# A change to a kernel

A Trainium2 kernel in raw Bass. Each change is traced through the code before it is run; then its result is given, and at the end why.

## The inputs

The reference program's inputs, by name, type and shape:

~~~text
L0_attn_x: float32 [8, 512, 256]
L0_attn_qw: float32 [256, 256]
L0_attn_qb: float32 [256]
L0_attn_kw: float32 [256, 256]
L0_attn_vw: float32 [256, 256]
L0_attn_vb: float32 [256]
L0_attn_ow: float32 [256, 256]
L0_attn_ob: float32 [256]
L0_attn_lna_w: float32 [256]
L0_attn_lnb_w: float32 [256]
L0_attn_lnc_w: float32 [16]
L0_attn_lnd_w: float32 [16]
L0_attn_lqw: float32 [16, 16]
L0_attn_lqb: float32 [16]
L0_attn_lkw: float32 [16, 16]
L0_attn_lkb: float32 [16]
L0_attn_lvw: float32 [16, 16]
L0_attn_lvb: float32 [16]
L0_ffn_router_weight: float32 [32, 256]
L0_ffn_router_bias: float32 [32]
L0_ffn_gate_w: float32 [32, 128, 256]
L0_ffn_up_w: float32 [32, 128, 256]
L0_ffn_down_w: float32 [32, 256, 128]
L0_ffn_shared_gate_w: float32 [256, 256]
L0_ffn_shared_up_w: float32 [256, 256]
L0_ffn_shared_down_w: float32 [256, 256]
~~~

## The kernel

This version passes the check below. Parts that the changes do not touch are left out, as marked.

~~~python
from contextlib import ExitStack
import numpy as np
import concourse.bass as bass
from concourse import mybir
F32 = mybir.dt.float32
BF16 = mybir.dt.bfloat16
I32 = mybir.dt.int32
U16 = mybir.dt.uint16
U32 = mybir.dt.uint32
ALU = mybir.AluOpType
ACT = mybir.ActivationFunctionType
AX = mybir.AxisListType
P = 128
BATCH, CTX, D = 8, 512, 256
HEADS, HD = 16, 16
ROWS = 16
TOKENS = BATCH * CTX
TT = TOKENS // P
REST = (CTX - ROWS) // ROWS
E, I, TOPK = 32, 128, 4
GROUPS, GSIZE, TOPG = 4, 8, 2
PAIRS = TOKENS * TOPK
KC = D // P
EPS = 1e-5
MASKED = -1e30
ITERATIONS = 3
DIFF_LIMIT, DIFF_FACTOR = 0.01, 0.1
ROUTE_SCALE = 2.5
SLOT_TILES = 160
assert (PAIRS + E * (P - 1)) // P <= SLOT_TILES
GROUPS_OF_TILES = [(1, 9), (9, 17), (17, 25), (25, 32)]
POOL_GROUP = 2
OUT_GROUPS = [(0, 1), (1, 9), (9, 17), (17, 25), (25, 29), (29, 32)]
LOADS = 8
CODE = 0x800
HOTS = 8
N_CONSTS = 27
STEPS = 12
WEIGHT_PARTS = 2 * TOPK + 2
SHARED_AT = [10, 11]
EXPERTS_AT = [s for s in range(STEPS) if s not in SHARED_AT]
NEXP = len(EXPERTS_AT)
BODIES = SLOT_TILES // NEXP
LATE = TT - BODIES
RING = 5
LAG = 3
EIDS = 12
assert LATE % 2 == 0 and NEXP == 2 * RING
ATT_STEPS = 4 + 6 * ITERATIONS - 1 + 3
LOGIT_STEPS = [4 + 6 * it + 2 for it in range(ITERATIONS)]
TILES_AT = [0, 0, 8, 8, 8, 7] + [0] * (ATT_STEPS - 6)
ROUTED_AT = 5
assert sum(TILES_AT) == TT - 1 and TILES_AT[ROUTED_AT]
ROOTS = [1, 1, GROUPS_OF_TILES[0], GROUPS_OF_TILES[1], HEADS, GROUPS_OF_TILES[2], GROUPS_OF_TILES[3],
         *[HEADS] * ITERATIONS, 1]
ROW_PARTS = [("lna", D), ("lnb", D), ("ob", D), ("lqb", HD), ("lkb", HD), ("lvb", HD), ("lnc", HD),
             ("lnd", HD), ("bias", E)]
ROW_AT = {}
for _name, _n in ROW_PARTS:
    ROW_AT[_name] = (sum(n for _, n in ROW_PARTS[:len(ROW_AT)]), _n)
ROW_LEN = sum(n for _, n in ROW_PARTS)
def wait_count(eng, sem, body, per_body, offset, loop_from=1):
    if isinstance(body, int):
        if body * per_body + offset > 0:
            eng.wait_ge(sem, body * per_body + offset)
    else:
        assert loop_from * per_body + offset > 0
        eng.wait_ge(sem, body * per_body + offset)
def late_loop(eng, parts, first):
    def turn_of(turn):
        for i in range(2):
            for part, offset in parts:
                if not isinstance(turn, int) or 0 <= 2 * turn + i + offset < LATE:
                    part(turn, i + offset)
    first()
    turn_of(0)
    turn_of(1)
    with eng.Fori(2, LATE // 2 - 1) as turn:
        turn_of(turn)
    for turn in range(LATE // 2 - 1, LATE // 2 + 2):
        turn_of(turn)
def build_program(nc, x, qkvo, gate_up, down, sh_gate_up, sh_down, router, rows, cols, local, out,
                  tokens_dram, pairs_dram):
    ctx = ExitStack()
    with ctx:
        def sb(name, shape, dt=F32):
            return ctx.enter_context(nc.sbuf_tensor(name, shape, dt))
        def sem(name):
            return ctx.enter_context(nc.semaphore(name))
        bank = [ctx.enter_context(nc.psum_tensor(f"bank{i}", [P, 512], F32)) for i in range(8)]
# ... lines 91 to 94 left out
        x_sb = sb("x_sb", [P, TT, D])
# ... lines 96 to 111 left out
        def row(name):
            a, n = ROW_AT[name]
            return row_sb[:, a:a + n]
        scratch = sb("scratch", [P, 4 * TOPK * D])
        def piece(k, n=1):
            return scratch[:, k * TT * E:(k + n) * TT * E]
        sc3 = piece(0).rearrange("p (t e) -> p t e", e=E)
        sel = piece(1)
        hot_b = piece(2, 2).bitcast(BF16).rearrange("p (k t e) -> p k t e", k=TOPK, e=E)
        load4 = gu_w[:, 0:2 * LOADS].rearrange("p (s e) c i -> p s (e c i)", s=LOADS
                                               ).rearrange("p s (k d) -> p s k d", k=TOPK)
        work = sb("work", [P, 3, TT * E])
        small = sb("small", [P, 7, TT * GROUPS])
        idxf = sb("idxf", [P, TT, TOPK])
        e_row = sb("e_row", [P, 8, E])
        code_u = sb("code_u", [P, TT * TOPK], U16)
        lower = sb("lower", [P, P], BF16)
        ones_b = sb("ones_b", [P, P], BF16)
        iota_b = sb("iota_b", [P, SLOT_TILES, HOTS], BF16)
        iota_e = sb("iota_e", [P, E])
        iota_g = sb("iota_g", [P, GROUPS])
        iota_p = sb("iota_p", [P, 2])
        ecol = sb("ecol", [P, 4])
        loopb = sb("loopb", [P, 22 * D])
        def lb(k, n=1):
            return loopb[:, k * D:(k + n) * D]
        xg = lb(0, RING).rearrange("p (r d) -> p r d", d=D)
# ... lines 139 to 147 left out
        late_up = lb(2, 2).rearrange("p (r n) -> p r n", r=2)
        late_h = lb(17, 2).rearrange("p (r n) -> p r n", r=2)
        late_hidT = lb(19, 2).rearrange("p (r m t) -> p r m t", r=2, m=2)
        late_out = [lb(4), lb(21)]
        hotr = lb(0, 4).bitcast(BF16).rearrange("p (b r h) -> p b r h", b=2, h=HOTS)
        hotj = lb(11, 5).bitcast(BF16).rearrange("p (b j h) -> p b j h", b=2, h=HOTS)
        top8 = dn_w[:, 18, :].rearrange("p (t j) -> p t j", j=8)
        idx8 = dn_w[:, 19, :].bitcast(U32).rearrange("p (t j) -> p t j", j=8)
        slots = lb(7, 4)
        slot_f = slots[:, 0:TT * TOPK].rearrange("p (t k) -> p t k", k=TOPK)
        slot_i = slots[:, P:4 * P].bitcast(I32).rearrange("p (m n) -> p m n", m=3)
        slot_b = slots[:, 4 * P:5 * P].bitcast(BF16).rearrange("p (m n) -> p m n", m=2)
        table_out = sb("table_out", [P, 1])
# ... lines 161 to 186 left out
        x_in = [sem(f"x_in{g}") for g in range(len(GROUPS_OF_TILES))]
# ... lines 188 to 190 left out
        consts_made = sem("consts_made")
        bias_added = sem("bias_added")
# ... lines 193 to 202 left out
        att_exp = sem("att_exp")
        dve_seq = sem("dve_seq")
        pool_seq = sem("pool_seq")
        scores_done = sem("scores_done")
        hot_ready = sem("hot_ready")
        counts_done = sem("counts_done")
        pairs_hot = sem("pairs_hot")
        pairs_used = sem("pairs_used")
        rows_hot = sem("rows_hot")
        codes_done = sem("codes_done")
        ecol_ready = sem("ecol_ready")
        eid_turned = sem("eid_turned")
        tables_ready = sem("tables_ready")
        gathered = [sem(f"gathered{k}") for k in range(RING)]
        scattered = [sem(f"scattered{k}") for k in range(NEXP)]
        shared_in = sem("shared_in")
# ... lines 219 to 244 left out
        tile_summed = sem("tile_summed")
        stored = sem("stored")
# ... lines 247 to 251 left out
        out_rest = out[:, ROWS:CTX, :].rearrange("b (q j) d -> b q (j d)", j=REST)
# ... lines 253 to 257 left out
        def _(sp):
            sp.dma_start(x_sb[:, 0, :], x[:, 0:ROWS, :]).then_inc(att_x_in, 16)
            sp.dma_start(row_sb[:, :], rows.to_broadcast([P, ROW_LEN])).then_inc(small_in, 16)
            sp.dma_start(rt_w[:, :, :], router).then_inc(small_in, 16)
            for g, (a, b) in enumerate(GROUPS_OF_TILES):
                sp.dma_start(x_sb[:, a:b, :].rearrange("p j d -> p (j d)"),
                             x_rest[:, :, (a - 1) * D:(b - 1) * D]).then_inc(x_in[g], 16)
            for n, t in enumerate(tile_order):
                if n == TT - 1:
                    for m in range(4):
                        e = slice(8 * m, 8 * m + 8)
                        sp.dma_start(gu_w[:, e], gate_up[:, e]).then_inc(expert_w_in, 16)
                    sp.dma_start(sgu_w[:, :, :, :], sh_gate_up).then_inc(expert_w_in, 16)
                    sp.dma_start(sdn_w[:, :, :], sh_down).then_inc(expert_w_in, 16)
                sp.wait_ge(xn_ready, n + 1)
                sp.dma_start(tok_tiles[:, t, :], xn[:, n % 4, :]).then_inc(tok_stored[n % 4], 16)
            sp.wait_ge(hot_ready, 2)
            for m in range(4):
                e = slice(8 * m, 8 * m + 8)
                sp.dma_start(dn_w[:, e], down[:, e]).then_inc(expert_w_in, 16)
            for s in range(4):
                sp.wait_ge(tok_stored[s], 16 * (TT // 4))
            sp.wait_ge(tables_ready, 1)
            sp.dma_start(xs[:, 0, :], tok_tiles[:, 0, :]).then_inc(shared_in, 16)
            sp.wait_ge(weights_made, 1)
            sp.dma_start(late_x[:, :, :].rearrange("p t d -> p (t d)"),
                         tok_tiles[:, TT - LATE:TT, :].rearrange("p t d -> p (t d)")).then_inc(late_in, 16)
            with sp.Fori(1, BODIES) as body:
                sp.wait_ge(x_turned, body * STEPS)
                sp.dma_start(xs[:, 0, :], tok_tiles[:, bass.ds(body, 1), :].rearrange("p a d -> p (a d)")
                             ).then_inc(shared_in, 16)
            for k in range(NEXP):
                sp.wait_ge(scattered[k], 16 * BODIES)
            for t in range(TT):
                if t >= LOADS:
                    sp.wait_ge(tile_summed, t - LOADS + 1)
                sp.dma_start(load4[:, t % LOADS].rearrange("p k d -> p (k d)"), pair_tiles[:, t, :]
                             ).then_inc(pairs_in[t % LOADS], 16)
        @block.gpsimd
        def _(pool):
            made = [0]
            def const(ins):
                made[0] += 1
                ins.then_inc(consts_made, 1)
                pool.wait_ge(consts_made, made[0])
            const(pool.memset(half[:, :], -0.5))
            const(pool.memset(ident[:, :], 0.0))
            const(pool.affine_select(ident[:, :], ident[:, :], [[-1, P]], ALU.not_equal, 1.0, base=0,
                                     channel_multiplier=1))
            rstds = [0]
            def inverse_root(what):
                rstds[0] += 1
                pool.wait_ge(var_ready, rstds[0])
                if what == HEADS:
                    pool.tensor_tensor(hst[:, 3, :], hst[:, 2, :], half[:, 0:HEADS], ALU.pow).then_inc(rstd_ready, 1)
                else:
                    a, b = (0, 1) if what == 1 else what
                    pool.tensor_tensor(rstd[:, a:b], var_e[:, a:b], half[:, a:b], ALU.pow).then_inc(rstd_ready, 1)
# ... lines 316 to 325 left out
            for g in range(4):
                q = batch_mask[32 * g:32 * g + 32]
                const(pool.affine_select(q[:, 0, :], q[:, 0, :], [[0, ROWS]], ALU.is_ge, MASKED, base=ROWS - 1,
                                         channel_multiplier=-1))
                const(pool.affine_select(q[:, 1, :], q[:, 1, :], [[0, ROWS]], ALU.is_ge, MASKED, base=-ROWS,
                                         channel_multiplier=1))
            inverse_root(ROOTS[1])
            const(pool.iota(iota_b[:, :, :], [[1, SLOT_TILES], [0, HOTS]], base=0, channel_multiplier=0,
                            allow_small_or_imprecise_dtypes=True))
            const(pool.iota(iota_e[:, :], [[1, E]], base=0, channel_multiplier=0,
                            allow_small_or_imprecise_dtypes=True))
            const(pool.iota(iota_g[:, :], [[1, GROUPS]], base=0, channel_multiplier=0,
                            allow_small_or_imprecise_dtypes=True))
# ... lines 339 to 342 left out
            const(pool.affine_select(lower[:, :], ones_b[:, :], [[1, P]], ALU.is_gt, 0.0, base=0,
                                     channel_multiplier=-1))
            const(pool.memset(tok_at[:, SLOT_TILES:], 0))
            assert made[0] == N_CONSTS
            for what in ROOTS[2:]:
                inverse_root(what)
                if what == GROUPS_OF_TILES[0]:
                    a, b = GROUPS_OF_TILES[POOL_GROUP]
                    pool.wait_ge(small_in, 32)
                    pool.wait_ge(x_in[POOL_GROUP], 16)
                    pool.tensor_tensor(x_sb[:, a:b, :], x_sb[:, a:b, :],
                                       row("ob").unsqueeze(1).to_broadcast([P, b - a, D]),
                                       ALU.add).then_inc(bias_added, 1)
            for s in range(4):
                pool.wait_ge(tok_stored[s], 16 * (TT // 4))
            pool.wait_ge(tables_ready, 1)
            def gather(k, index):
                pool.indirect_dma_start(out=xg[:, k, :], out_offset=None, in_=tokens_dram,
                                        in_offset=bass.IndirectOffsetOnAxis(ap=index, axis=0)
                                        ).then_inc(gathered[k], 16)
            for k in range(RING):
                gather(k, tok_at[:, k:k + 1])
            def wait_before_dma(sem_, body, per_body, offset):
                wait_count(pool, sem_, body, per_body, offset)
                if not isinstance(body, int):
                    pool.sem_inc(pool_seq, 1)
            def scatter(body, u):
                back, column = divmod(u, NEXP)
                if column % RING == 0:
                    wait_before_dma(pairs_staged, body, 2, 2 * back + column // RING + 1)
                wait_before_dma(y_ready, body, STEPS, back * STEPS + EXPERTS_AT[column] + 1)
                pool.indirect_dma_start(out=pairs_dram,
                                        out_offset=bass.IndirectOffsetOnAxis(ap=stage_s[:, column:column + 1], axis=0),
                                        in_=yb[column], in_offset=None, bounds_check=PAIRS - 1,
                                        oob_is_err=False).then_inc(scattered[column], 16)
            def body_of(body, first, last):
                for u, step in enumerate(EXPERTS_AT):
                    k = u % RING
                    if k == 0:
                        wait_before_dma(tokens_staged, body, 2, 1 + u // RING)
                    if not (last and u >= NEXP - RING):
                        wait_before_dma(x_turned, body, STEPS, step + 1)
                        gather(k, stage_g[:, u:u + 1])
                    if not (first and u < LAG):
                        scatter(body, u - LAG)
# ... lines 388 to 391 left out
            for u in range(NEXP - LAG, NEXP):
                scatter(BODIES - 1, u)
            def late_input(turn, i):
                wait_count(pool, late_turned, turn, 2, i - 1, 2)
                src = late_x[:, 2 * turn + i, :] if isinstance(turn, int) else (
                    late_x[:, bass.ds(turn * 2 + i, 1), :].rearrange("p a d -> p (a d)"))
                pool.tensor_copy(xs[:, i % 2, :], src).then_inc(late_ready, 1)
            def late_gating(turn, i):
                wait_count(pool, late_gated, turn, 2, i + 1, 2)
                wait_count(pool, late_hturned, turn, 2, i - 1, 2)
                pool.tensor_tensor(late_h[:, i % 2], late_silu[:, i % 2], late_up[:, i % 2], ALU.mult
                                   ).then_inc(late_hid, 1)
            def late_add(turn, i):
                wait_count(pool, late_y, turn, 2, i + 1, 2)
                if isinstance(turn, int):
                    xt = x_sb[:, TT - LATE + 2 * turn + i, :]
                else:
                    xt = x_sb[:, bass.ds(turn * 2 + (TT - LATE + i), 1), :].rearrange("p a d -> p (a d)")
                pool.tensor_tensor(xt, xt, late_out[i % 2], ALU.add).then_inc(late_added, 1)
            pool.wait_ge(late_in, 16)
            pool.wait_ge(x_turned, BODIES * STEPS)
            late_loop(pool, [(late_gating, 0), (late_add, -3), (late_input, 2)], first=lambda: (
                late_input(0, 0), late_input(0, 1)))
        @block.scalar
        def _(act):
            act.dma_start(w4[:, :, :, :], qkvo).then_inc(attw_in, 16)
            act.dma_start(col_sb[:, :], cols).then_inc(attw_in, 16)
            act.dma_start(local_sb[:, :, :], local).then_inc(attw_in, 16)
            def normalise(n, t):
                if n >= 4:
                    act.wait_ge(tok_stored[n % 4], 16 * (n // 4))
                    act.wait_ge(xn_turned, n - 3)
                act.activation(xn[:, n % 4, :], x_sb[:, t, :], ACT.Identity, bias=shift[:, t:t + 1],
                               scale=rstd[:, t:t + 1]).then_inc(xn_ready, 1)
            def keep_turned(n):
                act.wait_ge(xn_turned, n + 1)
                if n >= 2:
                    act.wait_ge(logits_done, n - 1)
                act.activation(xnT[:, n % 2], turn_ps[n % 2], ACT.Copy).then_inc(xnT_ready, 1)
            def scores(a, b):
                for h in range(2):
                    lo, hi = max(a, 16 * h), min(b, 16 * h + 16)
                    if lo < hi:
                        act.activation(sc3[:, lo:hi, :], logit_ps[h][:, (lo - 16 * h) * E:(hi - 16 * h) * E]
                                       .rearrange("p (t e) -> p t e", e=E), ACT.Sigmoid).then_inc(scores_done, 1)
            def load_table(function):
                act.activation(table_out[:, :], half[:, 0:1], function)
            act.wait_ge(consts_made, 1)
            n = exps = 0
            for step, tiles in enumerate(TILES_AT):
# ... lines 442 to 455 left out
                if step in LOGIT_STEPS:
                    act.wait_ge(att_exp, 2 * exps + 1)
                    act.activation(prob, prob, ACT.Exp, scale=float(HD) ** -0.5).then_inc(att_exp, 1)
                    exps += 1
                if step + 1 in LOGIT_STEPS:
# ... lines 461 to 467 left out
            load_table(ACT.Sigmoid)
            act.wait_ge(norm_ready, len(GROUPS_OF_TILES) + 1)
            normalise(n, 0)
            keep_turned(n)
            act.wait_ge(logits_done, TT)
            scores(0, 1)
            load_table(ACT.Silu)
            def keep_x(body, step):
                wait_count(act, x_turned, body, STEPS, step + 1)
                wait_count(act, gu_done, body, STEPS, step - 1)
                act.activation(xT[:, step % 2], turn_ps[step % 2], ACT.Copy).then_inc(xT_ready, 1)
            def gate(body, step):
                wait_count(act, gu_done, body, STEPS, step + 1)
                wait_count(act, hid_ready, body, STEPS, step - 1)
                act.activation(silu[:, step % 2], bank[2 + step % 2][:, 0:I], ACT.Silu).then_inc(silu_done, 1)
            def stage_tokens(body, h):
                for k in range(RING):
                    wait_count(act, gathered[k], body, 16 * 2, 16 * h if not isinstance(body, int) or body else 0)
                at, first = h * RING, body * NEXP + h * RING
                act.activation(stage_g[:, at:at + RING], tok_at[:, bass.ds(first + RING, RING)], ACT.Copy
                               ).then_inc(tokens_staged, 1)
            def stage_pairs(body, h):
                for k in range(RING):
                    wait_count(act, scattered[h * RING + k], body, 16, 0)
                at, first = h * RING, body * NEXP + h * RING
                act.activation(stage_s[:, at:at + RING], pair_at[:, bass.ds(first, RING)], ACT.Copy
                               ).then_inc(pairs_staged, 1)
            def body_of(body, last):
                for step in range(STEPS):
                    gate(body, step)
                    if not (last and step + 2 >= STEPS):
                        keep_x(body, step + 2)
                    if step in (0, RING):
                        stage_pairs(body, step // RING)
                    if step == RING - 3 and not (isinstance(body, int) and body == 0):
                        stage_tokens(body, 1)
                    if step == NEXP - 3 and not last:
                        stage_tokens(body + 1, 0)
# ... lines 506 to 514 left out
            def late_keep_x(turn, i):
                wait_count(act, late_turned, turn, 2, i + 1, 2)
                wait_count(act, late_gu, turn, 2, i - 1, 2)
                act.activation(xT[:, i % 2], turn_ps[i % 2], ACT.Copy).then_inc(late_xT, 1)
            def late_gate(turn, i):
                wait_count(act, late_gu, turn, 2, i + 1, 2)
                wait_count(act, late_hid, turn, 2, i - 1, 2)
                gu = bank[2 + i % 2][:, :].rearrange("p (m k i) -> p m k i", m=2, k=2)
                act.activation(late_silu[:, i % 2].rearrange("p (m i) -> p m i", m=2), gu[:, :, 0, :], ACT.Silu)
                act.activation(late_up[:, i % 2].rearrange("p (m i) -> p m i", m=2), gu[:, :, 1, :], ACT.Copy
                               ).then_inc(late_gated, 1)
            def late_keep_hid(turn, i):
                wait_count(act, late_hturned, turn, 2, i + 1, 2)
                wait_count(act, late_down, turn, 2, i - 1, 2)
                act.activation(late_hidT[:, i % 2].rearrange("p m t -> p (m t)"), bank[4 + i % 2][:, 0:2 * P], ACT.Copy
                               ).then_inc(late_hT, 1)
            def late_keep_y(turn, i):
                wait_count(act, late_down, turn, 2, i + 1, 2)
                wait_count(act, late_added, turn, 2, i - 1, 2)
                act.activation(late_out[i % 2], bank[6 + i % 2][:, 0:D], ACT.Copy).then_inc(late_y, 1)
            act.wait_ge(gu_done, BODIES * STEPS)
            late_loop(act, [(late_gate, 0), (late_keep_x, 1), (late_keep_hid, -1), (late_keep_y, -2)],
                      first=lambda: late_keep_x(0, 0))
            for g, (a, b) in enumerate(OUT_GROUPS):
                act.wait_ge(tile_summed, b)
                if g == 0:
                    act.dma_start(out[:, 0:ROWS, :], x_sb[:, 0, :]).then_inc(stored, 16)
                else:
                    act.dma_start(out_rest[:, :, (a - 1) * D:(b - 1) * D],
                                  x_sb[:, a:b, :].rearrange("p j d -> p (j d)")).then_inc(stored, 16)
            act.wait_ge(stored, 16 * len(OUT_GROUPS))
        @block.tensor
        def _(pe):
            pe.wait_ge(consts_made, 3)
            pe.wait_ge(small_in, 32)
            def turn(n):
                pe.wait_ge(xn_ready, n + 1)
                if n >= 2:
                    pe.wait_ge(xnT_ready, n - 1)
                for c in range(KC):
                    ins = pe.transpose(turn_ps[n % 2][:, c, :], xn[:, n % 4, c * P:(c + 1) * P], ident[:, :])
                ins.then_inc(xn_turned, 1)
            def logits(n, t):
                pe.wait_ge(xnT_ready, n + 1)
                o = logit_ps[t // 16][:, (t % 16) * E:(t % 16 + 1) * E]
                for c in range(KC):
                    ins = pe.matmul(o, xnT[:, n % 2, c, :], rt_w[:, c, :], start=(c == 0), stop=(c == KC - 1),
                                    skip_group_check=True)
                ins.then_inc(logits_done, 1)
            step, turned = [0], [0]
            def after_dve():
                for _ in range(TILES_AT[step[0]]):
                    n = turned[0]
                    turn(n)
                    if n:
                        logits(n - 1, tile_order[n - 1])
                    turned[0] += 1
                if step[0] == ROUTED_AT:
                    logits(TT - 2, tile_order[TT - 2])
                step[0] += 1
                pe.wait_ge(att_ready, step[0])
# ... lines 576 to 656 left out
                                            start=(k == 0), stop=(k == TOPK - 1), skip_group_check=True)
            ins.then_inc(counts_done, 1)
            turns = TT * TOPK // (2 * HOTS)
            def codes(i, first=False, last=False):
                for b in range(2):
                    pe.wait_ge(pairs_hot, i * 2 + b + 1)
                    for h in range(HOTS):
                        ins = pe.matmul(bank[0][:, 0:SLOT_TILES], hotr[:, b, :, h], hotj[:, b, :, h],
                                        start=(first and b == h == 0), stop=(last and b == 1 and h == HOTS - 1))
                    ins.then_inc(pairs_used, 1)
            codes(0, first=True)
            with pe.Fori(1, turns - 1) as i:
                codes(i)
            codes(turns - 1, last=True)
# ... lines 671 to 689 left out
            def gate_up_of(body, step, eid):
                wait_count(pe, xT_ready, body, STEPS, step + 1)
                wait_count(pe, hid_ready, body, STEPS, step - 1)
                for c in range(KC):
                    if eid is None:
                        w = sgu_w[:, SHARED_AT.index(step), c, :]
                    else:
                        w = gu_w[:, bass.ds(eid, 1), c, :].rearrange("p a i -> p (a i)")
                    ins = pe.matmul(bank[2 + step % 2][:, 0:2 * I], xT[:, step % 2, c, :], w, start=(c == 0),
                                    stop=(c == KC - 1))
                ins.then_inc(gu_done, 1)
            def turn_hid(body, step):
                wait_count(pe, hid_ready, body, STEPS, step + 1)
                wait_count(pe, hidT_ready, body, STEPS, step - 1)
                pe.transpose(bank[4 + step % 2][:, 0:P], hid[:, step % 2], ident[:, :]).then_inc(hid_turned, 1)
            def down_of(body, step, eid):
                wait_count(pe, hidT_ready, body, STEPS, step + 1)
                wait_count(pe, y_ready, body, STEPS, step - 1)
                if eid is None:
                    w = sdn_w[:, SHARED_AT.index(step % STEPS), :]
                else:
                    w = dn_w[:, bass.ds(eid, 1), :].rearrange("p a d -> p (a d)")
                pe.matmul(bank[6 + step % 2][:, 0:D], hidT[:, step % 2], w, start=True, stop=True).then_inc(y_done, 1)
            def body_of(body, first, last):
                src = (eids[0:1, body, 0:NEXP] if isinstance(body, int)
                       else eids[0:1, bass.ds(body, 1), 0:NEXP].rearrange("p a n -> p (a n)"))
# ... lines 716 to 736 left out
            def late_turn(turn, i):
                wait_count(pe, late_ready, turn, 2, i + 1, 2)
                wait_count(pe, late_xT, turn, 2, i - 1, 2)
                for c in range(KC):
                    ins = pe.transpose(turn_ps[i % 2][:, c, :], xs[:, i % 2, c * P:(c + 1) * P], ident[:, :])
                ins.then_inc(late_turned, 1)
            def late_gate_up(turn, i):
                wait_count(pe, late_xT, turn, 2, i + 1, 2)
                wait_count(pe, late_gated, turn, 2, i - 1, 2)
                for m in range(2):
                    for c in range(KC):
                        ins = pe.matmul(bank[2 + i % 2][:, m * 2 * I:(m + 1) * 2 * I], xT[:, i % 2, c, :],
                                        sgu_w[:, m, c, :], start=(c == 0), stop=(c == KC - 1))
                ins.then_inc(late_gu, 1)
            def late_turn_hid(turn, i):
                wait_count(pe, late_hid, turn, 2, i + 1, 2)
                wait_count(pe, late_hT, turn, 2, i - 1, 2)
                for m in range(2):
                    ins = pe.transpose(bank[4 + i % 2][:, m * P:(m + 1) * P], late_h[:, i % 2, m * P:(m + 1) * P],
                                       ident[:, :])
                ins.then_inc(late_hturned, 1)
            def late_down_of(turn, i):
                wait_count(pe, late_hT, turn, 2, i + 1, 2)
                wait_count(pe, late_y, turn, 2, i - 1, 2)
                for m in range(2):
                    ins = pe.matmul(bank[6 + i % 2][:, 0:D], late_hidT[:, i % 2, m, :], sdn_w[:, m, :],
                                    start=(m == 0), stop=(m == 1))
                ins.then_inc(late_down, 1)
# ... lines 765 to 771 left out
        def _(dve):
            done = [0]
            def seq(ins):
                done[0] += 1
                ins.then_inc(dve_seq, 1)
                dve.wait_ge(dve_seq, done[0])
            roots = [0]
            def root():
                roots[0] += 1
                dve.wait_ge(rstd_ready, roots[0])
            def ask_root(a, b):
                dve.tensor_scalar(var_e[:, a:b], mv[:, a:b, 1:2].rearrange("p t a -> p (t a)"), EPS, None, ALU.add
                                  ).then_inc(var_ready, 1)
            def shifts(a, b):
                root()
                dve.scalar_tensor_tensor(shift[:, a:b], mv[:, a:b, 0:1].rearrange("p t a -> p (t a)"), -1.0,
                                         rstd[:, a:b], ALU.mult, ALU.mult).then_inc(norm_ready, 1)
            def statistics(g):
                a, b = GROUPS_OF_TILES[g]
                dve.wait_ge(x_in[g], 16)
                if g == POOL_GROUP:
                    dve.wait_ge(bias_added, 1)
                else:
                    seq(dve.tensor_tensor(x_sb[:, a:b, :], x_sb[:, a:b, :],
                                          row("ob").unsqueeze(1).to_broadcast([P, b - a, D]), ALU.add))
                for t in range(a, b):
                    ins = dve.bn_stats(stats[:, t, :], x_sb[:, t, :])
                seq(ins)
                for t in range(a, b):
                    ins = dve.bn_aggr(mv[:, t, :], stats[:, t, :])
                seq(ins)
                ask_root(a, b)
            def route(a, b):
                n = b - a
                TG = n * GROUPS
                dve.wait_ge(scores_done, 3 if a == 0 else 2)
                sel_ab = sel[:, a * E:b * E]
                sel3 = sel_ab.rearrange("p (t e) -> p t e", e=E)
                seq(dve.tensor_tensor(sel3, sc3[:, a:b, :], row("bias").unsqueeze(1).to_broadcast([P, n, E]), ALU.add))
                yield
                s8 = sel_ab.rearrange("p (n j) -> p n j", j=GSIZE)
                hi = work[:, 0, 0:TG * 4].rearrange("p (n j) -> p n j", j=4)
                lo = work[:, 0, TG * 4:TG * 8].rearrange("p (n j) -> p n j", j=4)
                dve.tensor_tensor(hi, s8[:, :, 0:4], s8[:, :, 4:8], ALU.max)
# ... lines 816 to 827 left out
                def groups(k):
                    return small[:, k, 0:TG].rearrange("p (t g) -> p t g", g=GROUPS)
# ... lines 830 to 865 left out
            def fill(parts):
                for _ in range(parts):
                    next(others, None)
            pes, exps = [0], [0]
            def to_pe(ins):
                ins.then_inc(att_ready, 1)
            def from_pe():
                pes[0] += 1
                dve.wait_ge(att_pe, pes[0])
            def by_scalar():
                pes[0] += 1
            dve.wait_ge(att_x_in, 16)
            x0 = x_sb[:, 0, :]
            def centred(dst, src):
                seq(dve.bn_stats(stats[:, 0, :], src))
                seq(dve.bn_aggr(mv[:, 0, :], stats[:, 0, :]))
                ask_root(0, 1)
                root()
                seq(dve.tensor_scalar(dst, src, mv[:, 0, 0:1], rstd[:, 0:1], ALU.subtract, ALU.mult))
            centred(at_c, x0)
            centred(at_d, at_c)
            dve.wait_ge(small_in, 32)
            dve.wait_ge(consts_made, N_CONSTS)
            dve.wait_ge(attw_in, 48)
            centre = hst[:, 5, 0:4]
            biases = row_sb[:, ROW_AT["lqb"][0]:ROW_AT["lqb"][0] + 2 * HD].rearrange("p (m d) -> p m d", m=2)
            for k, what in enumerate((local_sb[:, 0:2, :], biases)):
                mean = centre[:, 2 * k:2 * k + 2]
                seq(dve.tensor_reduce(mean, what, AX.X, ALU.add))
# ... lines 895 to 917 left out
            def heads(ap):
                return ap.rearrange("p (h d) -> p h d", d=HD)
            def per_head(ap):
                return ap.unsqueeze(2).to_broadcast([P, HEADS, HD])
            def per_dim(ap):
                return ap.unsqueeze(1).to_broadcast([P, HEADS, HD])
            def head_norm(dst, ps, bias, weight, fill_wait):
                seq(dve.tensor_tensor(heads(at_c), heads(ps), per_dim(row(bias)), ALU.add))
                seq(dve.tensor_tensor(at_d, at_c, at_c, ALU.mult))
                seq(dve.tensor_reduce(hst[:, 0, :], heads(at_d), AX.X, ALU.add))
                dve.tensor_scalar(hst[:, 2, :], hst[:, 0, :], 1.0 / HD, EPS, ALU.mult, ALU.add).then_inc(var_ready, 1)
                fill_wait()
                root()
                seq(dve.tensor_tensor(heads(at_c), heads(at_c), per_head(hst[:, 3, :]), ALU.mult))
                return dve.tensor_tensor(heads(dst), heads(at_c), per_dim(row(weight)), ALU.mult)
# ... lines 933 to 948 left out
            def per_row(ap):
                return ap.unsqueeze(2).to_broadcast([P, HEADS, 32])
# ... lines 951 to 1029 left out
            seq(dve.tensor_tensor(before_et, before_et, adj.unsqueeze(2).to_broadcast([P, E, TT]), ALU.add))
            pos3 = pos.rearrange("p (t e) -> p t e", e=E)
            for h in range(2):
                seq(dve.tensor_tensor(pos3[:, 16 * h:16 * h + 16, :],
                                      bank[4 + h][:, :].rearrange("p (t e) -> p t e", e=E),
                                      before_et[:, :, 16 * h:16 * h + 16].rearrange("p e t -> p t e"), ALU.add))
            for k in range(TOPK):
                seq(dve.tensor_tensor(cnt.rearrange("p (t e) -> p t e", e=E), hot_b[:, k], pos3, ALU.mult))
                seq(dve.tensor_reduce(slot_f[:, :, k:k + 1], cnt.rearrange("p (t e) -> p t e", e=E), AX.X, ALU.add))
            seq(dve.tensor_copy(slot_i[:, 0, :], slot_f[:, :, :].rearrange("p t k -> p (t k)")))
            seq(dve.tensor_scalar(slot_i[:, 1, :], slot_i[:, 0, :], P - 1, None, ALU.bitwise_and))
            seq(dve.tensor_scalar(slot_i[:, 2, :], slot_i[:, 0, :], 7, None, ALU.arith_shift_right))
            seq(dve.tensor_copy(slot_b[:, :, :], slot_i[:, 1:3, :]))
            codes_b = code_u[:, :].bitcast(BF16)
            def hot_pairs(i, first=False):
                for b in range(2):
                    if not first:
                        dve.wait_ge(pairs_used, i * 2 + b - 1)
                    g = (slice(b * HOTS, b * HOTS + HOTS) if first else bass.ds(i * (2 * HOTS) + b * HOTS, HOTS))
                    def by(column, n):
                        return column.unsqueeze(1).to_broadcast([P, n, HOTS])
                    dve.tensor_tensor(hotr[:, b], iota_b[:, 0:P, :], by(slot_b[:, 0, g], P), ALU.is_equal
                                      ).then_inc(rows_hot, 1)
                    dve.tensor_tensor(hotj[:, b], iota_b[:, :, :], by(slot_b[:, 1, g], SLOT_TILES), ALU.is_equal)
                    dve.wait_ge(rows_hot, i * 2 + b + 1)
                    dve.tensor_tensor(hotr[:, b], hotr[:, b], by(codes_b[:, g], P), ALU.mult).then_inc(pairs_hot, 1)
            hot_pairs(0, first=True)
            with dve.Fori(1, TT * TOPK // (2 * HOTS)) as i:
                hot_pairs(i)
            dve.wait_ge(pairs_used, TT * TOPK // HOTS)
            code_i = work[:, 0, 0:SLOT_TILES].bitcast(I32)
            pair_0 = work[:, 1, 0:SLOT_TILES].bitcast(I32)
# ... lines 1062 to 1085 left out
            def hidden(body, step):
                wait_count(dve, silu_done, body, STEPS, step + 1)
                wait_count(dve, hid_turned, body, STEPS, step - 1)
                dve.tensor_tensor(hid[:, step % 2], silu[:, step % 2], bank[2 + step % 2][:, I:2 * I], ALU.mult
                                  ).then_inc(hid_ready, 1)
            def keep_hid(body, step):
                wait_count(dve, hid_turned, body, STEPS, step + 1)
                wait_count(dve, y_done, body, STEPS, step - 1)
                dve.tensor_copy(hidT[:, step % 2], bank[4 + step % 2][:, 0:P]).then_inc(hidT_ready, 1)
            def keep_y(body, step):
# ... lines 1096 to 1106 left out
                else:
                    u = EXPERTS_AT.index(s)
                    wait_count(dve, scattered[u], body, 16, 16 * (step // STEPS))
                    dve.tensor_copy(yb[u], ps).then_inc(y_ready, 1)
            def body_of(body, first):
                for step in range(STEPS):
                    hidden(body, step)
                    if not (first and step < 1):
                        keep_hid(body, step - 1)
                    if not (first and step < 2):
                        keep_y(body, step - 2)
                    if first and 1 <= step <= WEIGHT_PARTS:
                        weights(step - 1)
# ... lines 1120 to 1125 left out
            for t in range(0, TT, 2):
                for k in range(TOPK):
                    for tile in (t, t + 1):
                        if k == 0:
                            dve.wait_ge(pairs_in[tile % LOADS], 16 * (tile // LOADS + 1))
                            if tile >= TT - LATE:
                                dve.wait_ge(late_added, tile - (TT - LATE) + 1)
                        else:
                            dve.wait_ge(added, t * (TOPK - 1) + (k - 1) * 2 + tile - t + 1)
                        ins = dve.scalar_tensor_tensor(x_sb[:, tile, :], load4[:, tile % LOADS, k, :],
                                                       wts[:, tile, k:k + 1], x_sb[:, tile, :], ALU.mult, ALU.add)
                        ins.then_inc(added if k < TOPK - 1 else tile_summed, 1)
def kernel(**inputs):
    import concourse.bacc as bacc
    from concourse.bass_utils import run_bass_kernel_spmd
    a = {n.replace("L0_attn_", "").replace("L0_ffn_", ""): np.asarray(v) for n, v in inputs.items()}
    def chunked(w):
        w = w.reshape(*w.shape[:-2], -1, P, w.shape[-1])
        return np.ascontiguousarray(np.moveaxis(w, -2, 0))
# ... lines 1145 to 1148 left out
    arrays = {
# ... lines 1150 to 1158 left out
        "in_local": np.ascontiguousarray(
            np.stack([np.tile(a[n].T, (P // HD, 1)) for n in ("lqw", "lkw", "lvw")], axis=1)),
    }
    nc = bacc.Bacc("TRN2", target_bir_lowering=False, num_devices=1)
    args = [nc.dram_tensor(n, v.shape, mybir.dt.from_np(v.dtype), kind="ExternalInput").ap()
            for n, v in arrays.items()]
    out = nc.dram_tensor("out", (BATCH, CTX, D), F32, kind="ExternalOutput").ap()
    tokens_dram = nc.dram_tensor("tokens_dram", (TOKENS, D), F32).ap()
    pairs_dram = nc.dram_tensor("pairs_dram", (PAIRS, D), F32).ap()
# ... lines 1168 to 1171 left out
~~~

## The check

Each version is built for the chip and then run in the instruction-level simulator with its race detector on. The run must end, and the outputs must be finite and agree with the reference within bounds. A version can fail by a data race, a semaphore race, a deadlock, NaN or inf, wrong values, a read of memory that it has not written, or a refusal by the build. The simulator fills memory that was never written with NaN and refuses most reads of bytes that still belong to an earlier tile.

## Change 1, to the kernel above

~~~diff
--- before.py
+++ after.py
@@ -29,11 +29,13 @@
 SLOT_TILES = 160
 assert (PAIRS + E * (P - 1)) // P <= SLOT_TILES
 GROUPS_OF_TILES = [(1, 9), (9, 17), (17, 25), (25, 32)]
-POOL_GROUP = 2
-OUT_GROUPS = [(0, 1), (1, 9), (9, 17), (17, 25), (25, 29), (29, 32)]
+POOL_GROUPS = [2, 3]
+OUT_GROUPS = [(0, 1), (1, 9), (9, 17), (17, 25), (25, 28), (28, 30), (30, 32)]
 LOADS = 8
 CODE = 0x800
 HOTS = 8
+CODED = 5
+N_MASKS = 20
 N_CONSTS = 27
 STEPS = 12
 WEIGHT_PARTS = 2 * TOPK + 2
@@ -151,6 +153,7 @@
         late_out = [lb(4), lb(21)]
         hotr = lb(0, 4).bitcast(BF16).rearrange("p (b r h) -> p b r h", b=2, h=HOTS)
         hotj = lb(11, 5).bitcast(BF16).rearrange("p (b j h) -> p b j h", b=2, h=HOTS)
+        code_f = lb(16)[:, 0:TT * TOPK]
         top8 = dn_w[:, 18, :].rearrange("p (t j) -> p t j", j=8)
         idx8 = dn_w[:, 19, :].bitcast(U32).rearrange("p (t j) -> p t j", j=8)
         slots = lb(7, 4)
@@ -206,10 +209,13 @@
         scores_done = sem("scores_done")
         hot_ready = sem("hot_ready")
         counts_done = sem("counts_done")
+        places_ready = sem("places_ready")
+        places_hot = sem("places_hot")
         pairs_hot = sem("pairs_hot")
         pairs_used = sem("pairs_used")
         rows_hot = sem("rows_hot")
-        codes_done = sem("codes_done")
+        pairs_coded = sem("pairs_coded")
+        codes_kept = sem("codes_kept")
         ecol_ready = sem("ecol_ready")
         eid_turned = sem("eid_turned")
         tables_ready = sem("tables_ready")
@@ -288,11 +294,25 @@
                              ).then_inc(shared_in, 16)
             for k in range(NEXP):
                 sp.wait_ge(scattered[k], 16 * BODIES)
+            def store(a, b):
+                if b == 1:
+                    sp.dma_start(out[:, 0:ROWS, :], x_sb[:, 0, :]).then_inc(stored, 16)
+                else:
+                    sp.dma_start(out_rest[:, :, (a - 1) * D:(b - 1) * D],
+                                 x_sb[:, a:b, :].rearrange("p j d -> p (j d)")).then_inc(stored, 16)
             for t in range(TT):
                 if t >= LOADS:
                     sp.wait_ge(tile_summed, t - LOADS + 1)
                 sp.dma_start(load4[:, t % LOADS].rearrange("p k d -> p (k d)"), pair_tiles[:, t, :]
                              ).then_inc(pairs_in[t % LOADS], 16)
+                for a, b in OUT_GROUPS:
+                    if b == t - LOADS + 1:
+                        store(a, b)
+            for a, b in OUT_GROUPS:
+                if b > TT - LOADS:
+                    sp.wait_ge(tile_summed, b)
+                    store(a, b)
+            sp.wait_ge(stored, 16 * len(OUT_GROUPS))
         @block.gpsimd
         def _(pool):
             made = [0]
@@ -329,6 +349,7 @@
                                          channel_multiplier=-1))
                 const(pool.affine_select(q[:, 1, :], q[:, 1, :], [[0, ROWS]], ALU.is_ge, MASKED, base=-ROWS,
                                          channel_multiplier=1))
+            assert made[0] == N_MASKS
             inverse_root(ROOTS[1])
             const(pool.iota(iota_b[:, :, :], [[1, SLOT_TILES], [0, HOTS]], base=0, channel_multiplier=0,
                             allow_small_or_imprecise_dtypes=True))
@@ -346,13 +367,18 @@
             assert made[0] == N_CONSTS
             for what in ROOTS[2:]:
                 inverse_root(what)
-                if what == GROUPS_OF_TILES[0]:
-                    a, b = GROUPS_OF_TILES[POOL_GROUP]
+                if what in GROUPS_OF_TILES[0:2]:
+                    g = POOL_GROUPS[GROUPS_OF_TILES.index(what)]
+                    a, b = GROUPS_OF_TILES[g]
                     pool.wait_ge(small_in, 32)
-                    pool.wait_ge(x_in[POOL_GROUP], 16)
+                    pool.wait_ge(x_in[g], 16)
                     pool.tensor_tensor(x_sb[:, a:b, :], x_sb[:, a:b, :],
                                        row("ob").unsqueeze(1).to_broadcast([P, b - a, D]),
                                        ALU.add).then_inc(bias_added, 1)
+            pool.wait_ge(places_ready, 1)
+            for k in range(TOPK // 2, TOPK):
+                pool.tensor_tensor(work[:, k - 1, :], hot_b[:, k].rearrange("p t e -> p (t e)"), sel, ALU.mult
+                                   ).then_inc(places_hot, 1)
             for s in range(4):
                 pool.wait_ge(tok_stored[s], 16 * (TT // 4))
             pool.wait_ge(tables_ready, 1)
@@ -410,7 +436,7 @@
                 pool.tensor_tensor(xt, xt, late_out[i % 2], ALU.add).then_inc(late_added, 1)
             pool.wait_ge(late_in, 16)
             pool.wait_ge(x_turned, BODIES * STEPS)
-            late_loop(pool, [(late_gating, 0), (late_add, -3), (late_input, 2)], first=lambda: (
+            late_loop(pool, [(late_input, 2), (late_gating, 0), (late_add, -3)], first=lambda: (
                 late_input(0, 0), late_input(0, 1)))
         @block.scalar
         def _(act):
@@ -472,6 +498,21 @@
             act.wait_ge(logits_done, TT)
             scores(0, 1)
             load_table(ACT.Silu)
+            act.activation(code_f[:, :], code_u[:, :].bitcast(BF16), ACT.Copy).then_inc(codes_kept, 1)
+            act.wait_ge(codes_kept, 1)
+            def code_pairs(i):
+                for b in range(2):
+                    act.wait_ge(rows_hot, i * 2 + b + 1)
+                    for h in range(CODED):
+                        if isinstance(i, int):
+                            scale = code_f[:, b * HOTS + h:b * HOTS + h + 1]
+                        else:
+                            scale = code_f[:, bass.ds(i * (2 * HOTS) + (b * HOTS + h), 1)]
+                        ins = act.activation(hotr[:, b, :, h], hotr[:, b, :, h], ACT.Copy, scale=scale)
+                    ins.then_inc(pairs_coded, 1)
+            code_pairs(0)
+            with act.Fori(1, TT * TOPK // (2 * HOTS)) as i:
+                code_pairs(i)
             def keep_x(body, step):
                 wait_count(act, x_turned, body, STEPS, step + 1)
                 wait_count(act, gu_done, body, STEPS, step - 1)
@@ -535,14 +576,6 @@
             act.wait_ge(gu_done, BODIES * STEPS)
             late_loop(act, [(late_gate, 0), (late_keep_x, 1), (late_keep_hid, -1), (late_keep_y, -2)],
                       first=lambda: late_keep_x(0, 0))
-            for g, (a, b) in enumerate(OUT_GROUPS):
-                act.wait_ge(tile_summed, b)
-                if g == 0:
-                    act.dma_start(out[:, 0:ROWS, :], x_sb[:, 0, :]).then_inc(stored, 16)
-                else:
-                    act.dma_start(out_rest[:, :, (a - 1) * D:(b - 1) * D],
-                                  x_sb[:, a:b, :].rearrange("p j d -> p (j d)")).then_inc(stored, 16)
-            act.wait_ge(stored, 16 * len(OUT_GROUPS))
         @block.tensor
         def _(pe):
             pe.wait_ge(consts_made, 3)
@@ -660,6 +693,7 @@
             def codes(i, first=False, last=False):
                 for b in range(2):
                     pe.wait_ge(pairs_hot, i * 2 + b + 1)
+                    pe.wait_ge(pairs_coded, i * 2 + b + 1)
                     for h in range(HOTS):
                         ins = pe.matmul(bank[0][:, 0:SLOT_TILES], hotr[:, b, :, h], hotj[:, b, :, h],
                                         start=(first and b == h == 0), stop=(last and b == 1 and h == HOTS - 1))
@@ -789,8 +823,8 @@
             def statistics(g):
                 a, b = GROUPS_OF_TILES[g]
                 dve.wait_ge(x_in[g], 16)
-                if g == POOL_GROUP:
-                    dve.wait_ge(bias_added, 1)
+                if g in POOL_GROUPS:
+                    dve.wait_ge(bias_added, POOL_GROUPS.index(g) + 1)
                 else:
                     seq(dve.tensor_tensor(x_sb[:, a:b, :], x_sb[:, a:b, :],
                                           row("ob").unsqueeze(1).to_broadcast([P, b - a, D]), ALU.add))
@@ -805,6 +839,7 @@
                 n = b - a
                 TG = n * GROUPS
                 dve.wait_ge(scores_done, 3 if a == 0 else 2)
+                dve.wait_ge(consts_made, N_CONSTS)
                 sel_ab = sel[:, a * E:b * E]
                 sel3 = sel_ab.rearrange("p (t e) -> p t e", e=E)
                 seq(dve.tensor_tensor(sel3, sc3[:, a:b, :], row("bias").unsqueeze(1).to_broadcast([P, n, E]), ALU.add))
@@ -885,7 +920,7 @@
             centred(at_c, x0)
             centred(at_d, at_c)
             dve.wait_ge(small_in, 32)
-            dve.wait_ge(consts_made, N_CONSTS)
+            dve.wait_ge(consts_made, N_MASKS)
             dve.wait_ge(attw_in, 48)
             centre = hst[:, 5, 0:4]
             biases = row_sb[:, ROW_AT["lqb"][0]:ROW_AT["lqb"][0] + 2 * HD].rearrange("p (m d) -> p m d", m=2)
@@ -1033,9 +1068,15 @@
                 seq(dve.tensor_tensor(pos3[:, 16 * h:16 * h + 16, :],
                                       bank[4 + h][:, :].rearrange("p (t e) -> p t e", e=E),
                                       before_et[:, :, 16 * h:16 * h + 16].rearrange("p e t -> p t e"), ALU.add))
+            dve.sem_inc(places_ready, 1)
             for k in range(TOPK):
-                seq(dve.tensor_tensor(cnt.rearrange("p (t e) -> p t e", e=E), hot_b[:, k], pos3, ALU.mult))
-                seq(dve.tensor_reduce(slot_f[:, :, k:k + 1], cnt.rearrange("p (t e) -> p t e", e=E), AX.X, ALU.add))
+                mine = cnt.rearrange("p (t e) -> p t e", e=E)
+                if k < TOPK // 2:
+                    seq(dve.tensor_tensor(mine, hot_b[:, k], pos3, ALU.mult))
+                else:
+                    mine = work[:, k - 1, :].rearrange("p (t e) -> p t e", e=E)
+                    dve.wait_ge(places_hot, k - TOPK // 2 + 1)
+                seq(dve.tensor_reduce(slot_f[:, :, k:k + 1], mine, AX.X, ALU.add))
             seq(dve.tensor_copy(slot_i[:, 0, :], slot_f[:, :, :].rearrange("p t k -> p (t k)")))
             seq(dve.tensor_scalar(slot_i[:, 1, :], slot_i[:, 0, :], P - 1, None, ALU.bitwise_and))
             seq(dve.tensor_scalar(slot_i[:, 2, :], slot_i[:, 0, :], 7, None, ALU.arith_shift_right))
@@ -1052,7 +1093,11 @@
                                       ).then_inc(rows_hot, 1)
                     dve.tensor_tensor(hotj[:, b], iota_b[:, :, :], by(slot_b[:, 1, g], SLOT_TILES), ALU.is_equal)
                     dve.wait_ge(rows_hot, i * 2 + b + 1)
-                    dve.tensor_tensor(hotr[:, b], hotr[:, b], by(codes_b[:, g], P), ALU.mult).then_inc(pairs_hot, 1)
+                    mine = slice(b * HOTS + CODED, b * HOTS + HOTS) if first else (
+                        bass.ds(i * (2 * HOTS) + b * HOTS + CODED, HOTS - CODED))
+                    dve.tensor_tensor(hotr[:, b, :, CODED:HOTS], hotr[:, b, :, CODED:HOTS],
+                                      codes_b[:, mine].unsqueeze(1).to_broadcast([P, P, HOTS - CODED]), ALU.mult
+                                      ).then_inc(pairs_hot, 1)
             hot_pairs(0, first=True)
             with dve.Fori(1, TT * TOPK // (2 * HOTS)) as i:
                 hot_pairs(i)
~~~

### Trace

1. The diff, hunk by hunk.
- Constants: `POOL_GROUPS = [2, 3]`, seven `OUT_GROUPS`, `CODED = 5`, `N_MASKS = 20`.
- `code_f` is `lb(16)[:, 0:128]`.
- Semaphores: adds `places_ready`, `places_hot`, `pairs_coded`, `codes_kept`; drops `codes_done`.
- SP: takes over the output stores and the final wait on `stored`.
- Pool: asserts 20 constants; adds the bias for groups 2 and 3; forms two products into `work[:, 1]` and `work[:, 2]`; runs `late_input` first.
- ACT: copies `code_u` to `code_f`, scales `hotr` columns h = 0..4, loses the stores.
- PE: an extra wait on `pairs_coded`.
- DVE: waits for 20 constants at first and 27 in `route`; takes two products from Pool; scales only h = 5..7.

2. Bias groups. After the root of (1,9), index 0, Pool adds to tiles 17..24 and raises `bias_added` to 1. After the root of (9,17), index 1, it adds to tiles 25..31 and raises it to 2. Does DVE match? `POOL_GROUPS.index(g) + 1` gives 1 for g=2 and 2 for g=3. Pool waits for `small_in` 32 and `x_in[g]`, both DMAs that SP issues without waiting for Pool. Roots of groups 2 and 3 stand later in `ROOTS` than both adds, so neither side waits on the other in a ring.

3. Constants. Before the new assert the printed code has 3 plus 8 from the mask loop; the other 9 are in the omitted lines. After it come three iotas, two in omitted lines, `lower` and `tok_at`: 20+3+2+2 = 27, consistent. Which use could now outrun a constant? `iota_e` and `iota_g` belong to routing, and `route` now waits for 27 before its first operation. The later `iota_b` and PE's counting follow it by DVE order and `hot_ready`. Pool reaches 27 after root 1, which both `centred` calls request, so the wait can be met.

4. `code_u` on ACT. Its writer is omitted; it is a bit pattern based on `CODE`, and the old DVE code guarded it only by the constants wait, with two constants unprinted. Is ACT ordered after it? ACT's printed early wait is `consts_made` 1, but it also waits for `norm_ready` 5. Those increments follow DVE waits on `rstd_ready` 3 and more, which Pool gives only after all 27 constants, each waited on. If instead routing wrote it, the lines are hidden; the printed `code_u` allocation and the count of two remaining constants (`iota_p`, `code_u`) fit the constant reading. `codes_kept` 1 then orders ACT's own read of `code_f` as a scale pointer; the Trainium skill (VectorE page) reports stale ScalarE reads without a semaphore for an accumulator output used as the next op's scale.

5. `code_f` placement. `lb(16)` covers columns 4096..4351. `hotr` takes 0..3, `slots` 7..10, `hotj` 11..15, `late_h` 17..18, `late_hidT` 19..20. No printed view live in this phase contains 16. The omitted views in lines 139 to 147 may contain it; body users follow `tables_ready`, after PE has used all codes. An omitted count-phase user cannot be judged.

6. The pair loop, with 128/16 = 8 turns. Turn 0, b=0: DVE writes `hotr[0]`, `rows_hot` 1. ACT waits for 1, scales h=0..4 in place by `code_f` columns 0..4, and the fifth raises `pairs_coded` to 1. DVE waits for 1 itself, scales h=5..7 by columns 5..7, `pairs_hot` 1. PE waits for both, then reads h=0..7. Turn 3, b=1: `rows_hot`, `pairs_coded`, `pairs_hot` 8; columns 56..60 by ACT, 61..63 by DVE. Turn 7, b=1: count 16, columns 120..124 and 125..127. All columns are covered once.

7. Can DVE overwrite `hotr[b]` while ACT still scales it? Turn i waits `pairs_used` at 2i+b-1; for i=1, b=0 that is 1. PE raises 1 only after `pairs_coded` 1. That closes it, ACT executing in FIFO order. The five ACT columns and three DVE columns interleave within 16-byte groups but share no byte. PE's release also covers `hotj`.

8. Arithmetic of the split. Copy with an fp32 [P,1] scale multiplies 0 or 1 by a bf16 value held exactly in fp32; the result fits bf16. The ScalarE page of the Trainium skill allows pointer scale operands and lists copy in every set. A register-held scale offset is a new form; the printed rules show no bar.

9. Places. The last position add goes through `seq`, so DVE has waited for its completion before `sem_inc(places_ready, 1)`; the increment is not an early sequencer signal. Pool multiplies `hot_b[:, 2]` and `[:, 3]` by `sel` into `work[:, 1]` and `work[:, 2]`. DVE waits `places_hot` 1 for k=2 and 2 for k=3, reading the same slots. All Pool operands are SBUF. Do `pos` and `sel` coincide, and is `cnt` outside these two slots? Those definitions lie in omitted lines; no conflict is printed. `pair_0` in `work[:, 1]` is written after both reductions.

10. Could Pool's wait for `places_ready` stall earlier work? It stands after all roots, and the remaining DVE path needs nothing else from Pool until `tables_ready`. ACT's new loop likewise precedes only body work, and the printed ACT program had nothing else there.

11. Late order. In step n, `late_input` writes tile n+2 after `late_turned` n+1, meaning tile n is turned. Gating of n needs `late_gated` n+1, which itself follows tile n's turn, so moving the input ahead adds no circular demand. For n=0 the first two inputs are already given. Middle n=4 waits for 5 and writes `xs` slot 0 after tile 4 left it. The last steps skip by the bound on `LATE`.

12. Stores. t=8 waits for `tile_summed` 1 and stores (0,1); t=16 waits for 9, t=24 for 17. After the loop b = 25, 28, 30, 32 remain, all above 24. DVE raises `tile_summed` in tile order, so b covers a..b-1. Seven stores give 112 and SP waits for 112. Loads are issued before a store at each t, and DVE pairs (0,1)...(30,31) find both loads issued: before t=8, eight are out; t=31 needs 24.

13. Removed waits: ACT's waits on `tile_summed` and `stored` go with its stores, and SP has their replacements. `codes_done` has no printed user. Three more semaphores net is small.

14. No printed access comes out unordered. The riskiest is the shared in-place scaling of `hotr`, closed by `pe.wait_ge(pairs_coded, i * 2 + b + 1)` together with DVE's wait on `pairs_used`. The residue is the hidden aliases of `lb(16)`, `pos` and `cnt`. The forecast is a pass.

Verdict before the run: it passes the check (chance of passing: 79 in 100).

### Result

The version passed the check.

## Why change 1 passed

A near version failed with a data race:

~~~text
RaceCondition: Single-core race (core 0)
WRITE(small) without proper synchronization with prior op WRITE(small) which is Activation instruction #83, but this WRITE is only synchronized with Activation instructions through #81.
Prior Instruction I-977 : ACT Activation out=[dt.float32@small_set:[[896, 128], [1, 128]]] in=[dt.bfloat16@code_u_set:[[128, 128], [1, 128]], 0, 1, 0] func=ActivationFunctionType.Copy  update:S[codes_kept]++1
Current Instruction I-3737 : DVE TensorTensor wait:S[dve_seq]>=84 out=[dt.float32@small_set:[[896, 128], [1, 4]]] in=[dt.float32@work_set+2048:[[3072, 128], [1, 4]], dt.float32@work_set+2060:[[3072, 128], [1, 4]]] op=AluOpType.add  update:S[dve_seq]++1
~~~

From that version to this one:

~~~diff
--- before.py
+++ after.py
@@ -127,5 +127,4 @@
         idxf = sb("idxf", [P, TT, TOPK])
         e_row = sb("e_row", [P, 8, E])
-        code_f = small[:, 0, :]
         code_u = sb("code_u", [P, TT * TOPK], U16)
         lower = sb("lower", [P, P], BF16)
@@ -155,4 +154,5 @@
         hotr = lb(0, 4).bitcast(BF16).rearrange("p (b r h) -> p b r h", b=2, h=HOTS)
         hotj = lb(11, 5).bitcast(BF16).rearrange("p (b j h) -> p b j h", b=2, h=HOTS)
+        code_f = lb(16)[:, 0:TT * TOPK]
         top8 = dn_w[:, 18, :].rearrange("p (t j) -> p t j", j=8)
         idx8 = dn_w[:, 19, :].bitcast(U32).rearrange("p (t j) -> p t j", j=8)
~~~

The weak place is where `code_f` lives. ACT makes its copy straight after `scores(0, 1)` and `load_table(ACT.Silu)`, with no wait on DVE, while DVE may still be routing tile 0. DVE's wait, `dve.wait_ge(scores_done, 3 if a == 0 else 2)`, covers only the sigmoid before the copy.

In the near version `code_f = small[:, 0, :]`. I-977 writes all 128 floats there, and I-3737 writes 4 floats at the same start. Four is `GROUPS` times one tile, so this is likely the routing of tile 0. The message says DVE is synchronised only through Activation #81, while the copy is #83. Those numbers fit the sigmoid, the table load and the copy in turn (likely). Nothing orders the two writes, so codes could also be overwritten before ACT reads them as `scale`.

`code_f = lb(16)[:, 0:TT * TOPK]` takes the buffer away from routing's scratch. It covers columns 4096 to 4223 of `loopb`, past `hotj` (11 to 15) and below `late_h` (17, 18). Lines 139 to 147 are left out, so other names there rest on the passing run.

The rule comes from the message: two engines' writes to the same bytes need a synchronisation that reaches the earlier one. `codes_kept` orders only ACT's own reads.

The trace in hindsight. The forecast was right. Step 5 decided it: it placed `code_f` in `lb(16)` and compared it with the printed views. It missed, though, that the copy can run beside DVE's routing of tile 0, which is what the near version exposes.



Step 4 took `code_u` for a Pool constant from a count, with its writer left out. Step 5's hidden views, step 9's `pos` and `cnt`, and part of step 3's count of 27 also rested on left-out lines. The pass settles these for the simulator: no race was found on `lb(16)`, `work` or `code_u`. The register-held scale offset of step 8 was accepted by the build and the simulator; on a chip it is not run.

To carry over. When a new buffer is put in borrowed scratch, start its life at the writer's earliest possible issue, and check every other engine's use of those bytes from that point, not just from the phase that reads the buffer.
